# A change to a kernel

A Trainium2 kernel in Tile. Each change is traced through the code before it is run; then its result is given, and at the end why.

## The inputs

The reference program's inputs, by name, type and shape:

~~~text
x: float32 [16, 128, 512]
ctx_1024: float32 [16, 2048, 512]
L0_xattn_wq: float32 [512, 512]
L0_xattn_bq: float32 [512]
L0_xattn_wk: float32 [512, 512]
L0_xattn_bk: float32 [512]
L0_xattn_wv: float32 [512, 512]
L0_xattn_bv: float32 [512]
L0_xattn_wo: float32 [512, 512]
L0_xattn_bo: float32 [512]
L0_attn_in_proj_w: float32 [2048, 512]
L0_attn_conv_w: float32 [1024, 4]
L0_attn_conv_b: float32 [1024]
L0_attn_x_proj_w: float32 [64, 1024]
L0_attn_dt_proj_w: float32 [1024, 32]
L0_attn_dt_proj_b: float32 [1024]
L0_attn_A_log: float32 [1024, 16]
L0_attn_D: float32 [1024]
L0_attn_out_proj_w: float32 [512, 1024]
L0_attn_mlp_w1: float32 [2048, 512]
L0_attn_mlp_b1: float32 [2048]
L0_attn_mlp_w2: float32 [512, 2048]
L0_attn_mlp_b2: float32 [512]
L0_attn_norm1_w: float32 [512]
L0_ffn_cond: float32 [4, 2048, 256]
L0_ffn_mask: float32 [4, 2048]
L0_ffn_W_shared: float32 [512, 512]
L0_ffn_W_expert: float32 [512, 512]
L0_ffn_W_gate: float32 [512, 7]
L0_ffn_bias: float32 [512]
~~~

## The kernel

This version passes the check below. Parts that the changes do not touch are left out, as marked.

~~~python
from contextlib import ExitStack
import concourse.bass as bass
import concourse.tile as tile
from concourse import mybir
from concourse._compat import with_exitstack
from concourse.masks import make_identity
FP = mybir.dt.float32
AF = mybir.ActivationFunctionType
ALU = mybir.AluOpType
AX = mybir.AxisListType
PSUM = bass.MemoryType.PSUM
DRAM = bass.MemoryType.DRAM
P = 128
B, NQ, D, S = 16, 128, 512, 2048
H, HD = 16, 32
KC = D // P
SB = S // 512
DI, DS, DTR = 1024, 16, 32
EC = DI // P
DFF = 2048
FC = DFF // P
GB = 2
GT = GB * NQ
MB = 4
MT = MB * NQ
NE = 7
NH = 4
@with_exitstack
# ... lines 29 to 35 stand in the diff
    def const_in(name, shape):
        t = const.tile(shape, FP, tag=name, name=name)
        nc.gpsimd.dma_start(t, a[name])
        return t
    def row_in(pool, name):
        t = pool.tile([P, D], FP, tag=name, name=name)
        nc.gpsimd.dma_start(t, a[name].partition_broadcast(P))
        return t
    eps5 = const.tile([P, 1], FP, tag="eps5", name="eps5")
# ... lines 45 to 52 stand in the diff
    def moments(pool, dst, src):
        st = pool.tile([P, 6], FP, tag="st", name="st", bufs=4)
        nc.vector.bn_stats(st, src)
        nc.vector.bn_aggr(dst, st)
    def inv_sqrt(dst, src, eps):
        nc.scalar.activation(dst, src, AF.Sqrt, bias=eps)
        nc.vector.reciprocal(dst, dst)
    def mean_square(pool, dst, m):
# ... lines 61 to 145 stand in the diff
                        heads(ps)[:, oc, :],
                        wq[:, kc, oc * P : (oc + 1) * P],
                        xnT[:, kc, :],
                        start=(kc == 0),
                        stop=(kc == KC - 1),
                    )
            qT = pool.tile([P, KC, P], FP, tag="qT", name=f"qT{b}")
            for oc in range(KC):
                nc.scalar.activation(
                    qT[:, oc, :],
                    heads(ps)[:, oc, :],
                    AF.Identity,
                    bias=bq[:, oc : oc + 1],
# ... lines 159 to 535 stand in the diff
        ps_o = es.enter_context(tc.tile_pool(name="ps_o3", bufs=4, space=PSUM))
        ps_g = es.enter_context(tc.tile_pool(name="ps_g", bufs=1, space=PSUM))
        def fcon_in(name, shape):
            t = fcon.tile(shape, FP, tag=name, name=name)
            nc.gpsimd.dma_start(t, a[name])
            return t
        normw = row_in(fcon, "normw")
        b1 = fcon_in("b1", [P, FC])
        w2 = fcon_in("w2", [P, FC, D])
        b2 = row_in(fcon, "b2")
        wsh = fcon_in("wsh", [P, KC, D])
        wex = fcon_in("wex", [P, KC, D])
        wg = fcon_in("wg", [P, KC, NE])
        fbias = row_in(fcon, "fbias")
        ms = fcon.tile([P, B], FP, tag="ms", name="ms")
        mean_square(fcon, ms, mvz)
        inv_sqrt(rstd, ms, eps6)
        def hidden(m):
            zT = pool.tile([P, KC, MT], FP, tag="mT", name="mT", bufs=1)
            for i in range(MB):
                b = m * MB + i
                nc.vector.scalar_tensor_tensor(
                    xr[b], xr[b], rstd[:, b : b + 1], normw, ALU.mult, ALU.mult
                )
                ps = ps_w.tile([P, KC, P], FP, tag="ps", name="ps_mt")
                for kc in range(KC):
                    nc.tensor.transpose(ps[:, kc, :], xr[b][:, kc * P : (kc + 1) * P], ident)
                nc.vector.tensor_copy(zT[:, :, i * NQ : (i + 1) * NQ], ps)
            hs = []
            for fc in range(FC):
                ps = ps_w.tile([P, MT], FP, tag="ps", name="ps_h")
                for kc in range(KC):
                    nc.tensor.matmul(
                        ps,
                        w1[fc // 4][:, kc, (fc % 4) * P : (fc % 4 + 1) * P],
                        zT[:, kc, :],
# ... lines 572 to 574 left out
                t = pool.tile([P, MT], FP, tag="hs", name=f"hs{m}_{fc}", bufs=18)
                nc.scalar.activation(t, ps, AF.Gelu, bias=b1[:, fc : fc + 1])
                hs.append(t)
            return hs
        def second(m, hs):
            x1 = pool.tile([P, MB, D], FP, tag="x1", name="x1", bufs=1)
            nc.sync.dma_start(
                x1, x1d[m * MB : (m + 1) * MB].rearrange("b q d -> q b d")
            )
            mv2 = pool.tile([P, MB, 2], FP, tag="mv2", name="mv2")
            for i in range(MB):
                b = m * MB + i
                ps = ps_o.tile([P, D], FP, tag="o", name="ps_mlp")
                for fc in range(FC):
                    nc.tensor.matmul(
                        ps,
                        hs[fc][:, i * NQ : (i + 1) * NQ],
# ... lines 592 to 595 left out
                nc.gpsimd.tensor_tensor(xr[b], xr[b], b2, ALU.add)
                nc.vector.tensor_tensor(xr[b], xr[b], ps, ALU.add)
                moments(pool, mv2[:, i, :], xr[b])
            r2 = pool.tile([P, MB], FP, tag="r2", name="r2")
            mean_square(pool, r2, mv2)
            inv_sqrt(r2, r2, eps6)
            for i in range(MB):
                b = m * MB + i
                nc.vector.scalar_tensor_tensor(
                    xr[b], xr[b], r2[:, i : i + 1], normw, ALU.mult, ALU.mult
                )
                nc.vector.tensor_tensor(xr[b], xr[b], x1[:, i, :], ALU.add)
                moments(pool, mv2[:, i, :], xr[b])
            r3 = pool.tile([P, MB], FP, tag="r3", name="r3")
            inv_sqrt(r3, mv2[:, :, 1], eps5)
            return mv2, r3
        def experts(m, mv2, r3):
            pg = ps_g.tile([P, MB, NE], FP, tag="g", name="ps_g")
            fT = pool.tile([P, KC, MT], FP, tag="mT", name="fT", bufs=1)
            for i in range(MB):
                b = m * MB + i
                xf = pool.tile([P, D], FP, tag="xf", name="xf")
                nc.vector.tensor_scalar(
                    xf, xr[b], mv2[:, i, 0:1], r3[:, i : i + 1], ALU.subtract, ALU.mult
                )
                ps = ps_w.tile([P, KC, P], FP, tag="ps", name="ps_ft")
                for kc in range(KC):
                    nc.tensor.transpose(ps[:, kc, :], xf[:, kc * P : (kc + 1) * P], ident)
                nc.vector.tensor_copy(fT[:, :, i * NQ : (i + 1) * NQ], ps)
                for kc in range(KC):
                    nc.tensor.matmul(
                        pg[:, i, :],
                        fT[:, kc, i * NQ : (i + 1) * NQ],
# ... lines 629 to 633 left out
            nc.vector.tensor_reduce(gm, pg, AX.X, ALU.max)
            sc = pool.tile([P, MB, 8], FP, tag="sc", name="sc")
            nc.vector.memset(sc, 0.0)
            nc.vector.tensor_tensor(
                sc[:, :, 0:NE], pg, gm.to_broadcast([P, MB, NE]), ALU.subtract
            )
            nc.scalar.activation(sc[:, :, 0:NE], sc[:, :, 0:NE], AF.Exp)
            gs = pool.tile([P, MB, 1], FP, tag="gs", name="gs")
            nc.vector.tensor_reduce(gs, sc[:, :, 0:NE], AX.X, ALU.add)
            nc.vector.reciprocal(gs, gs)
            nc.vector.tensor_tensor(
                sc[:, :, 0:NE], sc[:, :, 0:NE], gs.to_broadcast([P, MB, NE]), ALU.mult
# ... lines 646 to 649 left out
            nc.vector.tensor_tensor(gs, top[:, :, 0:1], top[:, :, 1:2], ALU.add)
            nc.vector.reciprocal(gs, gs)
            nc.vector.tensor_tensor(
                top[:, :, 0:2], top[:, :, 0:2], gs.to_broadcast([P, MB, 2]), ALU.mult
            )
            nc.vector.tensor_tensor(gs, top[:, :, 0:1], top[:, :, 1:2], ALU.add)
            for i in range(MB):
                b = m * MB + i
                cols = slice(i * NQ, (i + 1) * NQ)
                pe = ps_o.tile([P, D], FP, tag="o", name="ps_e")
                psh = ps_o.tile([P, D], FP, tag="o", name="ps_sh")
                for ps, w in ((pe, wex), (psh, wsh)):
                    for kc in range(KC):
                        nc.tensor.matmul(
                            ps, fT[:, kc, cols], w[:, kc, :], start=(kc == 0), stop=(kc == KC - 1)
                        )
                r = pool.tile([P, D], FP, tag="res", name="res")
                nc.gpsimd.tensor_tensor(xr[b], xr[b], fbias, ALU.add)
                nc.vector.scalar_tensor_tensor(r, pe, gs[:, i, :], xr[b], ALU.mult, ALU.add)
                nc.vector.tensor_tensor(r, r, psh, ALU.add)
                nc.sync.dma_start(out[b], r)
        hs = hidden(0)
        for m in range(B // MB):
            norms = second(m, hs)
            if m + 1 < B // MB:
                hs = hidden(m + 1)
            experts(m, *norms)
def _layout(x, ctx_1024, **w):
    import numpy as np
    def rows(m):
        return m.reshape(-1, P, m.shape[1]).transpose(1, 0, 2)
    def chan(v):
        return v.reshape(-1, P).T
    def quarters(m):
        return np.stack([rows(m[:, i * 512 : (i + 1) * 512]) for i in range(4)])
    xa = {k[len("L0_xattn_") :]: v for k, v in w.items() if k.startswith("L0_xattn_")}
    sm = {k[len("L0_attn_") :]: v for k, v in w.items() if k.startswith("L0_attn_")}
# ... lines 687 to 732 left out
~~~

## The check

Each version is built for the chip and then run in the instruction-level simulator with its race detector on. The run must end, and the outputs must be finite and agree with the reference within bounds. A version can fail by a data race, a semaphore race, a deadlock, NaN or inf, wrong values, a read of memory that it has not written, or a refusal by the build. The simulator fills memory that was never written with NaN and refuses most reads of bytes that still belong to an earlier tile. Tile gives a tile its slot at its first write; tiles of one tag take their slots in the order in which the code first writes them, while other ready work may be reordered; a deadlock over slots is found when the kernel is built. The race detector takes semaphore waits and drains, with what follows from them, as order. Queue order serves between TensorE's matmuls and transposes, except in the row-tile case below; on another engine it does not order a compute instruction's write after an earlier compute instruction's read, whatever the distance. It also counts as data races, when nothing orders them, two engines on one PSUM bank and 32-partition quadrant, reads included; two matmuls from different row tiles of one tiling mode into one bank and quadrant; and two Pool instructions in which different Q7 cores both read or both write the same 16 partitions, the cores being counted from each operand's start partition. A wait on an engine's compute instruction covers its earlier compute instructions. Most reads of SBUF or PSUM bytes last written under another tensor's name are refused, padding included.

## Change 1, to the kernel above

~~~diff
--- before.py
+++ after.py
@@ -29,7 +29,6 @@
 def perceiver_layer(ctx: ExitStack, tc: tile.TileContext, a: dict, out: bass.AP):
     nc = tc.nc
     const = ctx.enter_context(tc.tile_pool(name="const", bufs=1))
-    wpool = ctx.enter_context(tc.tile_pool(name="wpool", bufs=4))
     dram = ctx.enter_context(tc.tile_pool(name="dram", bufs=1, space=DRAM))
     ident = const.tile([P, P], FP, tag="ident", name="ident")
     make_identity(nc, ident)
@@ -45,8 +44,9 @@
     nc.gpsimd.memset(eps5, 1e-5)
     eps6 = const.tile([P, 1], FP, tag="eps6", name="eps6")
     nc.gpsimd.memset(eps6, 1e-6)
-    xr = [const.tile([P, D], FP, tag=f"xr{b}", name=f"xr{b}") for b in range(B)]
     x1d = dram.tile([B, NQ, D], FP, tag="x1d", name="x1d")
+    zd = dram.tile([B, NQ, D], FP, tag="zd", name="zd")
+    bcd = dram.tile([B // GB, 2 * DS, GT], FP, tag="bcd", name="bcd")
     mv = const.tile([P, B, 2], FP, tag="mv", name="mv")
     rstd = const.tile([P, B], FP, tag="rstd", name="rstd")
     mvz = const.tile([P, B, 2], FP, tag="mvz", name="mvz")
@@ -61,85 +61,171 @@
         n = m.shape[1]
         nc.vector.tensor_tensor(dst, m[:, :, 0], m[:, :, 0], ALU.mult)
         nc.vector.tensor_tensor(dst, dst, m[:, :, 1], ALU.add)
-    def weights(name):
-        ts = []
-        for i in range(4):
-            t = wpool.tile([P, KC, 512], FP, tag="w8", name=f"{name}{i}")
-            nc.sync.dma_start(t, a[name][i])
-            ts.append(t)
-        return ts
+    def inv_sqrt_in_place(pool, dst, src, eps):
+        v = pool.tile([P, 1], FP, tag="rv", name="rv")
+        y = pool.tile([P, 1], FP, tag="ry", name="ry")
+        t = pool.tile([P, 1], FP, tag="rt", name="rt")
+        nc.vector.tensor_scalar_add(v, src, eps)
+        nc.scalar.activation(y, v, AF.Ln)
+        nc.scalar.activation(y, y, AF.Exp, scale=-0.5)
+        nc.vector.scalar_tensor_tensor(t, y, v, y, ALU.mult, ALU.mult)
+        nc.vector.tensor_scalar(t, t, -0.5, 1.5, ALU.mult, ALU.add)
+        nc.vector.tensor_tensor(dst, y, t, ALU.mult)
+    NG = B // GB
+    NU = B * SB * 4
+    LAG = 22
     with ExitStack() as es:
+        acon = es.enter_context(tc.tile_pool(name="acon", bufs=1))
         pool = es.enter_context(tc.tile_pool(name="att", bufs=2))
-        ps_s = es.enter_context(tc.tile_pool(name="ps_s", bufs=1, space=PSUM))
-        ps_w = es.enter_context(tc.tile_pool(name="ps_w", bufs=3, space=PSUM))
-        ps_a = es.enter_context(tc.tile_pool(name="ps_a", bufs=1, space=PSUM))
-        acon = es.enter_context(tc.tile_pool(name="acon", bufs=1))
+        ssm = es.enter_context(tc.tile_pool(name="ssm", bufs=2))
+        psum = es.enter_context(tc.tile_pool(name="psum", bufs=1, space=PSUM))
         es.enter_context(tc.manual_schedule())
-        bq = acon.tile([P, KC], FP, tag="bq", name="bq")
-        nc.gpsimd.dma_start(bq, a["bq"])
-        bk = acon.tile([P, KC], FP, tag="bk", name="bk")
-        nc.gpsimd.dma_start(bk, a["bk"])
-        bv = acon.tile([P, KC], FP, tag="bv", name="bv")
-        nc.gpsimd.dma_start(bv, a["bv"].rearrange("(c p) -> p c", p=P))
+        def acon_in(name, shape, src=None):
+            t = acon.tile(shape, FP, tag=name, name=name)
+            nc.gpsimd.dma_start(t, a[name] if src is None else src)
+            return t
+        banks = psum.tile([P, 4, 512], FP, tag="s", name="banks")
+        avp = psum.tile([P, 4, P], FP, tag="av", name="avp")
+        hst = psum.tile([P, NH, GT], FP, tag="h", name="hst")
+        kvp = psum.tile([P, 512], FP, tag="kv", name="kvp")
+        wk = acon.tile([P, KC, 512], FP, tag="wk", name="wk")
+        wv = acon.tile([P, KC, 512], FP, tag="wv", name="wv")
+        bq = acon_in("bq", [P, KC])
+        bk = acon_in("bk", [P, KC])
+        bv = acon_in("bv", [P, KC], a["bv"].rearrange("(c p) -> p c", p=P))
         bo = row_in(acon, "bo")
         scale = float(HD) ** -0.5
         nc.vector.tensor_scalar_mul(bq, bq, scale)
-        NU = B * SB * 4
+        ctx_t, kts, vts, qts, prs, pts, avs, stats, xts, wq_t, wo_t = ({} for _ in range(11))
+        def heads(ps):
+            return ps.rearrange("p (k q) -> p k q", q=P)
+        def load_ctx(g):
+            t = pool.tile([P, KC, 512], FP, tag="ctx", name=f"ctx{g}")
+            nc.sync.dma_start(t, a["ctxT"][g // SB, g % SB])
+            ctx_t[g] = t
+        def load_w(i, b):
+            t = pool.tile([P, KC, 512], FP, tag="wqo", name=f"wqo{i}_{b}", bufs=1)
+            nc.sync.dma_start(t, a["wqkvo"][i])
+            return t
+        def load_x(b):
+            t = pool.tile([P, D], FP, tag="x", name=f"x{b}", bufs=6)
+            nc.sync.dma_start(t, a["x"][b])
+            xts[b] = t
         def split(u):
             return u // 16, u // 4 % 4, u % 4
-        ctx_t, kts, vts, qts, pss, prs, pts, avp, avs, stats = ({} for _ in range(10))
-        def load_ctx(g):
-            t = pool.tile([P, KC, 512], FP, tag="ctx", name=f"ctx{g}", bufs=3)
-            nc.sync.dma_start(t, a["ctxT"][g // SB, g % SB])
-            ctx_t[g] = t
-        def ps_tile(name):
-            return ps_w.tile([P, 512], FP, tag="ps", name=name)
-        def heads(ps):
-            return ps.rearrange("p (k q) -> p k q", q=P)
         def k_mm(u):
-            ps = ps_tile("ps_k")
             hg = u % 4
             for kc in range(KC):
                 nc.tensor.matmul(
-                    ps,
+                    kvp,
                     wk[:, kc, hg * P : (hg + 1) * P],
                     ctx_t[u // 4][:, kc, :],
                     start=(kc == 0),
                     stop=(kc == KC - 1),
                 )
-            return ps
-        def k_out(u, ps):
+        def k_out(u):
             hg = u % 4
-            t = pool.tile([P, 512], FP, tag="kt", name=f"kt{u}", bufs=3)
-            nc.scalar.activation(t, ps, AF.Identity, bias=bk[:, hg : hg + 1])
+            t = pool.tile([P, 512], FP, tag="kt", name=f"kt{u}")
+            nc.vector.tensor_scalar(t, kvp, bk[:, hg : hg + 1], None, ALU.add)
             kts[u] = t
-        def v_mm(g, c):
-            ps = ps_tile("ps_v")
-            for kc in range(KC):
+        def v_mm(u):
+            hg = u % 4
+            for c in range(4):
+                for kc in range(KC):
+                    nc.tensor.matmul(
+                        kvp[:, c * P : (c + 1) * P],
+                        ctx_t[u // 4][:, kc, c * P : (c + 1) * P],
+                        wv[:, kc, hg * P : (hg + 1) * P],
+                        start=(kc == 0),
+                        stop=(kc == KC - 1),
+                    )
+        def v_out(u):
+            t = pool.tile([P, 512], FP, tag="v", name=f"v{u}", bufs=3)
+            nc.scalar.copy(t, kvp)
+            vts[u] = t
+        def scores(u):
+            b, sb, hg = split(u)
+            for j in range(4):
+                rows = slice(j * HD, (j + 1) * HD)
                 nc.tensor.matmul(
-                    ps,
-                    ctx_t[g][:, kc, c * P : (c + 1) * P],
-                    wv[:, kc, :],
-                    start=(kc == 0),
-                    stop=(kc == KC - 1),
-                )
-            return ps
-        def v_out(g, c, ps):
-            t = pool.tile([P, D], FP, tag="v", name=f"v{g}_{c}", bufs=9)
-            nc.vector.tensor_copy(t, ps)
-            vts[g, c] = t
-        def queries(b):
+                    banks[:, j, :], qts[b][rows, hg, :], kts[u][rows, :], start=True, stop=True
+                )
+            del kts[u]
+        def maxima(u):
+            b, sb, hg = split(u)
+            for j in (0, 2):
+                nc.vector.tensor_reduce(
+                    stats[b][0][:, sb, hg * 4 + j : hg * 4 + j + 2],
+                    banks[:, j : j + 2, :],
+                    AX.X,
+                    ALU.max,
+                    negate=True,
+                )
+        def exps(u):
+            b, sb, hg = split(u)
+            nm, sm = stats[b]
+            pr = pool.tile([P, 4, 512], FP, tag="pr", name=f"pr{u}", bufs=1)
+            for j in range(4):
+                h = hg * 4 + j
+                nc.scalar.activation(
+                    pr[:, j, :],
+                    banks[:, j, :],
+                    AF.Exp,
+                    bias=nm[:, sb, h : h + 1],
+                    accum_out=sm[:, sb, h : h + 1],
+                )
+            prs[u] = pr
+        def turn(u, i):
+            ps = heads(banks[:, i, :])
+            for j in range(4):
+                nc.tensor.transpose(ps[:, j, :], prs[u][:, j, i * P : (i + 1) * P], ident)
+            pT = pool.tile([P, 4, P], FP, tag="pT", name="pT", bufs=4)
+            if i % 2 == 0:
+                nc.vector.tensor_copy(pT, ps)
+            else:
+                nc.scalar.copy(pT, ps)
+            pts[u, i] = pT
+        def weighted(u):
+            b, sb, hg = split(u)
+            for i in range(4):
+                for j in range(4):
+                    nc.tensor.matmul(
+                        avp[j * HD : (j + 1) * HD, hg, :],
+                        vts[u][:, i * P + j * HD : i * P + (j + 1) * HD],
+                        pts[u, i][:, j, :],
+                        start=(i == 0),
+                        stop=(i == 3),
+                    )
+            for i in range(4):
+                del pts[u, i]
+            del vts[u], prs[u]
+            if hg == 3:
+                t = pool.tile([P, 4, P], FP, tag="avs", name=f"avs{b}_{sb}", bufs=5)
+                nc.scalar.copy(t, avp)
+                avs[b, sb] = t
+        def normal(b):
+            x = xts[b]
+            moments(pool, mv[:, b, :], x)
+            inv_sqrt_in_place(pool, rstd[:, b : b + 1], mv[:, b, 1:2], 1e-5)
             xn = pool.tile([P, D], FP, tag="xn", name="xn", bufs=1)
             nc.vector.tensor_scalar(
-                xn, xr[b], mv[:, b, 0:1], rstd[:, b : b + 1], ALU.subtract, ALU.mult
-            )
-            nc.gpsimd.tensor_tensor(xr[b], xr[b], bo, ALU.add)
-            ps = ps_tile("ps_xt")
+                xn, x, mv[:, b, 0:1], rstd[:, b : b + 1], ALU.subtract, ALU.mult
+            )
+            nc.gpsimd.tensor_tensor(x, x, bo, ALU.add)
+            xts[b, "n"] = xn
+            nm = pool.tile([P, SB, H], FP, tag="nm", name=f"nm{b}")
+            sm = pool.tile([P, SB, H], FP, tag="sm", name=f"sm{b}")
+            stats[b] = nm, sm
+        def turned(b, ps):
+            xn = xts.pop((b, "n"))
             for kc in range(KC):
                 nc.tensor.transpose(heads(ps)[:, kc, :], xn[:, kc * P : (kc + 1) * P], ident)
             xnT = pool.tile([P, KC, P], FP, tag="xnT", name="xnT", bufs=1)
             nc.vector.tensor_copy(xnT, heads(ps))
-            ps = ps_tile("ps_q")
+            xts[b, "t"] = xnT
+        def queries(b, ps):
+            xnT = xts.pop((b, "t"))
+            wq = wq_t.pop(b)
             for oc in range(KC):
                 for kc in range(KC):
                     nc.tensor.matmul(
@@ -159,377 +245,323 @@
                     scale=scale,
                 )
             qts[b] = qT
-            nm = pool.tile([P, SB, H], FP, tag="nm", name=f"nm{b}")
-            sm = pool.tile([P, SB, H], FP, tag="sm", name=f"sm{b}")
-            stats[b] = nm, sm
-        def scores(u):
-            b, sb, hg = split(u)
-            ps = ps_s.tile([P, 4, 512], FP, tag="s", name="ps_scores")
-            for j in range(4):
-                rows = slice(j * HD, (j + 1) * HD)
-                nc.tensor.matmul(
-                    ps[:, j, :], qts[b][rows, hg, :], kts[u][rows, :], start=True, stop=True
-                )
-            del kts[u]
-            pss[u] = ps
-        def maxima(u):
-            b, sb, hg = split(u)
-            nc.vector.tensor_reduce(
-                stats[b][0][:, sb, hg * 4 : (hg + 1) * 4], pss[u], AX.X, ALU.max, negate=True
-            )
-        def exps(u):
-            b, sb, hg = split(u)
+        def joined(b):
             nm, sm = stats[b]
-            pr = pool.tile([P, 4, 512], FP, tag="pr", name=f"pr{u}")
-            for j in range(4):
-                h = hg * 4 + j
-                nc.scalar.activation(
-                    pr[:, j, :],
-                    pss[u][:, j, :],
-                    AF.Exp,
-                    bias=nm[:, sb, h : h + 1],
-                    accum_out=sm[:, sb, h : h + 1],
-                )
-            prs[u] = pr
-            del pss[u]
-        def turn(u, i):
-            ps = ps_tile("ps_pt")
-            for j in range(4):
-                nc.tensor.transpose(
-                    heads(ps)[:, j, :], prs[u][:, j, i * P : (i + 1) * P], ident
-                )
-            pT = pool.tile([P, 4, P], FP, tag="pT", name="pT", bufs=8)
-            if i % 2 == 0:
-                nc.scalar.copy(pT, heads(ps))
-            else:
-                nc.vector.tensor_copy(pT, heads(ps))
-            pts[u, i] = pT
-        def weighted(u):
-            b, sb, hg = split(u)
-            if hg == 0:
-                avp[u // 4] = ps_a.tile([P, 4, P], FP, tag="av", name="av")
-            av = avp[u // 4]
-            for i in range(4):
-                for j in range(4):
-                    cols = slice(hg * P + j * HD, hg * P + (j + 1) * HD)
-                    nc.tensor.matmul(
-                        av[j * HD : (j + 1) * HD, hg, :],
-                        vts[u // 4, i][:, cols],
-                        pts[u, i][:, j, :],
-                        start=(i == 0),
-                        stop=(i == 3),
-                    )
-            for i in range(4):
-                del pts[u, i]
-            if hg == 3:
-                t = pool.tile([P, 4, P], FP, tag="avs", name=f"avs{b}_{sb}", bufs=6)
-                nc.scalar.copy(t, av)
-                avs[b, sb] = t
-        def joined(b):
-            nm, sm = stats.pop(b)
             lo = pool.tile([P, 1, H], FP, tag="lo", name="lo")
-            nc.vector.tensor_reduce(
-                lo.rearrange("p a h -> p (a h)"), nm.rearrange("p s h -> p h s"), AX.X, ALU.min
-            )
+            flat = lo.rearrange("p a h -> p (a h)")
+            nc.vector.tensor_reduce(flat, nm.rearrange("p s h -> p h s"), AX.X, ALU.min)
             nc.vector.tensor_tensor(nm, lo.to_broadcast([P, SB, H]), nm, ALU.subtract)
             nc.scalar.activation(nm, nm, AF.Exp)
             nc.vector.tensor_tensor(sm, sm, nm, ALU.mult)
-            nc.vector.tensor_reduce(
-                lo.rearrange("p a h -> p (a h)"), sm.rearrange("p s h -> p h s"), AX.X, ALU.add
-            )
+            nc.vector.tensor_reduce(flat, sm.rearrange("p s h -> p h s"), AX.X, ALU.add)
             nc.vector.reciprocal(lo, lo)
             nc.vector.tensor_tensor(nm, nm, lo.to_broadcast([P, SB, H]), ALU.mult)
-            fx = pool.tile([P, SB * H, HD], FP, tag="fx", name="fx", bufs=1)
-            nc.gpsimd.tensor_copy(
-                fx, nm.rearrange("p s h -> p (s h)").unsqueeze(2).to_broadcast([P, SB * H, HD])
-            )
-            return fx.rearrange("p h d -> p (h d)")
-        def factors(fx, sb):
-            ps = ps_tile("ps_f")
+        fxs = {}
+        def spread_out(b, sb):
+            fx = pool.tile([P, H, HD], FP, tag="fx", name="fx")
+            nc.gpsimd.tensor_copy(fx, stats[b][0][:, sb, :].unsqueeze(2).to_broadcast([P, H, HD]))
+            fxs[b, sb] = fx.rearrange("p h d -> p (h d)")
+        def scaled(b, sb, ps):
+            fx = fxs.pop((b, sb))
             for hg in range(4):
-                k = sb * 4 + hg
-                nc.tensor.transpose(heads(ps)[:, hg, :], fx[:, k * P : (k + 1) * P], ident)
-            return ps
-        def scaled(b, sb, ps, aT):
+                nc.tensor.transpose(heads(ps)[:, hg, :], fx[:, hg * P : (hg + 1) * P], ident)
             t = avs.pop((b, sb))
             if sb == 0:
+                aT = pool.tile([P, KC, P], FP, tag="aT", name="aT", bufs=1)
+                avs[b] = aT
                 nc.vector.tensor_tensor(aT, t, heads(ps), ALU.mult)
             else:
                 nc.vector.tensor_tensor(t, t, heads(ps), ALU.mult)
-                nc.gpsimd.tensor_tensor(aT, aT, t, ALU.add)
-        def attended(b, aT):
-            ps = ps_tile("ps_o")
+                nc.gpsimd.tensor_tensor(avs[b], avs[b], t, ALU.add)
+        def attended(b, ps):
+            aT, wo, x = avs.pop(b), wo_t.pop(b), xts[b]
             for kc in range(KC):
                 nc.tensor.matmul(
                     ps, aT[:, kc, :], wo[:, kc, :], start=(kc == 0), stop=(kc == KC - 1)
                 )
-            nc.vector.tensor_tensor(xr[b], xr[b], ps, ALU.add)
-            nc.sync.dma_start(x1d[b], xr[b])
-            moments(pool, mv[:, b, :], xr[b])
-        nc.sync.dma_start(xr[0], a["x"][0])
-        ws = []
-        for i in range(4):
-            ws.append(wpool.tile([P, KC, 512], FP, tag="w8", name=f"wqkvo{i}"))
-        wq, wk, wv, wo = ws
+            nc.vector.tensor_tensor(x, x, ps, ALU.add)
+            nc.sync.dma_start(x1d[b], x)
+            moments(pool, mv[:, b, :], x)
+            inv_sqrt_in_place(pool, rstd[:, b : b + 1], mv[:, b, 1:2], 1e-5)
+        xproj = acon_in("xproj", [P, EC, DTR + 2 * DS])
+        dtproj = acon_in("dtproj", [DTR, DI])
+        convw = acon_in("convw", [P, EC, 4])
+        convb = acon_in("convb", [P, EC])
+        dtb = acon_in("dtb", [P, EC])
+        dskip = acon_in("dskip", [P, EC])
+        aneg = acon_in("alog", [P, EC, DS])
+        zTs, xas, zss, xds, bcs, dts, wts, ysum, ys, wts_in = ({} for _ in range(10))
+        def bt(t):
+            return t.rearrange("p (b t) -> p b t", b=GB)
+        def load_win(g, i):
+            t = ssm.tile([P, KC, P], FP, tag="ws", name=f"win{g}_{i}", bufs=4)
+            nc.sync.dma_start(t, a["win"][i // 4][:, :, (i % 4) * P : (i % 4 + 1) * P])
+            wts_in[g, i] = t
+        def load_wout(g, i, ec):
+            t = ssm.tile([P, KC, P], FP, tag="ws", name=f"wout{g}_{i}_{ec}", bufs=4)
+            nc.sync.dma_start(t.rearrange("p a b -> p (a b)"), a["wout"][:, ec, :])
+            wts_in[g, i, ec] = t.rearrange("p a b -> p (a b)")
+        def normed(b):
+            x = xts[b]
+            nc.vector.tensor_scalar(
+                x, x, mv[:, b, 0:1], rstd[:, b : b + 1], ALU.subtract, ALU.mult
+            )
+        def z_turned(b, ps):
+            g, i = divmod(b, GB)
+            if i == 0:
+                zTs[g] = ssm.tile([P, KC, GT], FP, tag="zT", name=f"zT{g}", bufs=1)
+            for kc in range(KC):
+                nc.tensor.transpose(heads(ps)[:, kc, :], xts[b][:, kc * P : (kc + 1) * P], ident)
+            nc.scalar.copy(zTs[g][:, :, i * NQ : (i + 1) * NQ], heads(ps))
+        def in_proj(g, i, ps):
+            w = wts_in.pop((g, i))
+            for kc in range(KC):
+                nc.tensor.matmul(
+                    ps, w[:, kc, :], zTs[g][:, kc, :], start=(kc == 0), stop=(kc == KC - 1)
+                )
+        def x_part(g, ec, ps):
+            ps = ps[:, 0:GT]
+            in_proj(g, ec, ps)
+            t = ssm.tile([P, GT], FP, tag="xa", name=f"xa{g}_{ec}", bufs=10)
+            nc.scalar.activation(
+                t, ps, AF.Identity, bias=convb[:, ec : ec + 1], scale=convw[:, ec, 3:4]
+            )
+            for k in (2, 1, 0):
+                s = 3 - k
+                nc.vector.scalar_tensor_tensor(
+                    bt(t)[:, :, s:],
+                    bt(ps)[:, :, 0 : NQ - s],
+                    convw[:, ec, k : k + 1],
+                    bt(t)[:, :, s:],
+                    ALU.mult,
+                    ALU.add,
+                )
+            xas[g, ec] = t
+        def z_part(g, ec, ps):
+            ps = ps[:, 0:GT]
+            in_proj(g, EC + ec, ps)
+            t = ssm.tile([P, GT], FP, tag="zs", name=f"zs{g}_{ec}", bufs=16)
+            nc.scalar.copy(t, ps)
+            zss[g, ec] = t
+        def silus(g, ts):
+            for ec in range(EC):
+                nc.scalar.activation(ts[g, ec], ts[g, ec], AF.Silu)
+            nc.scalar.preload_act_table_set("natural_log_exp_and_others")
+        def x_proj(g, ps):
+            ps = ps[0 : DTR + 2 * DS, 0:GT]
+            for ec in range(EC):
+                nc.tensor.matmul(
+                    ps, xproj[:, ec, :], xas[g, ec], start=(ec == 0), stop=(ec == EC - 1)
+                )
+            xd = ssm.tile([DTR + 2 * DS, GT], FP, tag="xd", name=f"xd{g}")
+            nc.vector.tensor_copy(xd, ps)
+            nc.sync.dma_start(bcd[g], xd[DTR:, :])
+            xds[g] = xd
+        def load_bc(g, q):
+            for base in (0, DS):
+                t = ssm.tile([P, NH, GT], FP, tag="bc", name=f"bc{g}_{q}_{base}", bufs=8)
+                rows = bcd[g, base + q * NH : base + (q + 1) * NH, :]
+                nc.sync.dma_start(
+                    t.rearrange("p n t -> p (n t)"),
+                    rows.rearrange("n t -> (n t)").partition_broadcast(P),
+                )
+                bcs[g, q, base > 0] = t
+        def dt_first(g, ec, ps):
+            ps = ps[:, 0:GT]
+            nc.tensor.matmul(
+                ps, dtproj[:, ec * P : (ec + 1) * P], xds[g][0:DTR, :], start=True, stop=True
+            )
+            e = ssm.tile([P, GT], FP, tag="e", name="e", bufs=1)
+            nc.scalar.activation(e, ps, AF.Abs, bias=dtb[:, ec : ec + 1])
+            nc.scalar.activation(e, e, AF.Exp, scale=-1.0)
+            dt = ssm.tile([P, GT], FP, tag="dt", name="dt")
+            nc.vector.tensor_scalar(dt, ps, dtb[:, ec : ec + 1], 0.0, ALU.add, ALU.max)
+            u = ssm.tile([P, GT], FP, tag="u", name="u", bufs=1)
+            nc.gpsimd.tensor_scalar(u, e, 1.0, 1.0, ALU.mult, ALU.add)
+            dts[g, ec] = dt, e, u
+        def dt_second(g, ec):
+            dt, e, u = dts[g, ec]
+            nc.vector.scalar_tensor_tensor(e, u, 1.0, e, ALU.subtract, ALU.subtract)
+            nc.scalar.activation(u, u, AF.Ln)
+            nc.gpsimd.tensor_tensor(dt, dt, e, ALU.subtract)
+            nc.gpsimd.tensor_tensor(dt, dt, u, ALU.add)
+            dx = ssm.tile([P, GT], FP, tag="dx", name="dx")
+            nc.gpsimd.tensor_tensor(dx, dt, xas[g, ec], ALU.mult)
+            dts[g, ec] = dt, dx
+        def inputs(g, r):
+            ec, q = divmod(r, 4)
+            w = ssm.tile([P, NH, GT], FP, tag="w", name="w", bufs=3)
+            dx = dts[g, ec][1]
+            nc.gpsimd.tensor_tensor(
+                w, dx.unsqueeze(1).to_broadcast([P, NH, GT]), bcs[g, q, False], ALU.mult
+            )
+            wts[g, r] = w
+        def decays(g, r):
+            ec, q = divmod(r, 4)
+            dt = dts[g, ec][0]
+            nc.vector.memset(hst.rearrange("p n (b t) -> p (n b) t", b=GB)[:, :, 0:1], 0.0)
+            for i in range(NH):
+                n = q * NH + i
+                nc.scalar.activation(
+                    bt(hst[:, i, :])[:, :, 1:], bt(dt)[:, :, 1:], AF.Exp, scale=aneg[:, ec, n : n + 1]
+                )
+            if q == 0:
+                y = ssm.tile([P, GT], FP, tag="y", name="y")
+                nc.scalar.activation(y, xas[g, ec], AF.Copy, scale=dskip[:, ec : ec + 1])
+                ys[g, ec] = y
+        def scan(g, r):
+            ec, q = divmod(r, 4)
+            w = wts.pop((g, r))
+            flat = hst.rearrange("p n t -> p (n t)")
+            nc.vector.tensor_tensor_scan(
+                flat, flat, w.rearrange("p n t -> p (n t)"), 0.0, ALU.mult, ALU.add
+            )
+            nc.vector.tensor_tensor(w, hst, bcs[g, q, True], ALU.mult)
+            if q == 0:
+                s = ssm.tile([P, 2, GT], FP, tag="ysum", name="ysum", bufs=1)
+                nc.gpsimd.tensor_tensor(s, w[:, 0:2, :], w[:, 2:4, :], ALU.add)
+                ysum[g, ec] = s
+            else:
+                s = ysum[g, ec]
+                nc.gpsimd.tensor_tensor(s, s, w[:, 0:2, :], ALU.add)
+                nc.gpsimd.tensor_tensor(s, s, w[:, 2:4, :], ALU.add)
+            if q == 3:
+                y = ys.pop((g, ec))
+                nc.gpsimd.tensor_tensor(y, y, s[:, 0, :], ALU.add)
+                nc.gpsimd.tensor_tensor(y, y, s[:, 1, :], ALU.add)
+                nc.gpsimd.tensor_tensor(zss[g, ec], y, zss[g, ec], ALU.mult)
+                del ysum[g, ec], xas[g, ec], dts[g, ec]
+        def projected(g, i, ps):
+            b = g * GB + i
+            x = xts.pop(b)
+            for ec in range(EC):
+                nc.tensor.matmul(
+                    ps,
+                    zss[g, ec][:, i * NQ : (i + 1) * NQ],
+                    wts_in.pop((g, i, ec)),
+                    start=(ec == 0),
+                    stop=(ec == EC - 1),
+                )
+                if ec + 4 < EC:
+                    load_wout(g, i, ec + 4)
+            nc.vector.tensor_tensor(x, x, ps, ALU.add)
+            moments(pool, mvz[:, b, :], x)
+            nc.sync.dma_start(zd[b], x)
+        early, late, loads = ({} for _ in range(3))
+        def put(where, u, f):
+            where.setdefault(u, []).append(f)
+        for b in range(B):
+            s = 16 * b
+            if b:
+                put(loads, s - 8, lambda b=b: load_x(b))
+                put(loads, s - 8, lambda b=b: wq_t.update({b: load_w(0, b)}))
+                put(early, s - 6, lambda b=b: normal(b))
+                put(late, s - 5, lambda ps, b=b: turned(b, ps))
+                put(late, s - 4, lambda ps, b=b: queries(b, ps))
+            e = s + 16
+            put(loads, e - 2, lambda b=b: wo_t.update({b: load_w(3, b)}))
+            put(early, e + 1, lambda b=b: joined(b))
+            for sb in range(SB):
+                put(early, e + 1 + sb, lambda b=b, sb=sb: spread_out(b, sb))
+                put(late, e + 2 + sb, lambda ps, b=b, sb=sb: scaled(b, sb, ps))
+            put(late, e + 6, lambda ps, b=b: attended(b, ps))
+            put(early, e + 7, lambda b=b: normed(b))
+            put(late, e + 8, lambda ps, b=b: z_turned(b, ps))
+        for g in range(NG):
+            p = 32 * (g + 1)
+            for ec in range(EC):
+                put(loads, p + 7 + ec, lambda g=g, ec=ec: load_win(g, ec))
+                put(loads, p + 7 + ec, lambda g=g, ec=ec: load_win(g, EC + ec))
+                put(late, p + 9 + ec, lambda ps, g=g, ec=ec: x_part(g, ec, ps))
+                put(late, p + 9 + ec, lambda ps, g=g, ec=ec: z_part(g, ec, ps))
+            put(early, p + 17, lambda g=g: silus(g, xas))
+            put(late, p + 18, lambda ps, g=g: x_proj(g, ps))
+            for q in range(4):
+                put(loads, p + 19 + q, lambda g=g, q=q: load_bc(g, q))
+            put(early, p + 19, lambda g=g: silus(g, zss))
+            s = p + LAG
+            for ec in range(EC):
+                put(late, s - 3 + 4 * ec, lambda ps, g=g, ec=ec: dt_first(g, ec, ps))
+                put(early, s - 2 + 4 * ec, lambda g=g, ec=ec: dt_second(g, ec))
+            for i in range(GB):
+                for ec in range(4):
+                    put(loads, s + 32 + 2 * i, lambda g=g, i=i, ec=ec: load_wout(g, i, ec))
+                put(late, s + 33 + 2 * i, lambda ps, g=g, i=i: projected(g, i, ps))
+        load_x(0)
         nc.sync.dma_start(wk, a["wqkvo"][1])
         load_ctx(0)
         nc.sync.dma_start(wv, a["wqkvo"][2])
-        nc.sync.dma_start(wq, a["wqkvo"][0])
-        load_ctx(1)
-        nc.sync.dma_start(wo, a["wqkvo"][3])
-        for b in range(1, B):
-            nc.sync.dma_start(xr[b], a["x"][b])
-        k_out(0, k_mm(0))
-        for c in range(4):
-            v_out(0, c, v_mm(0, c))
-        moments(pool, mv[:, 0, :], xr[0])
-        inv_sqrt(rstd[:, 0:1], mv[:, 0:1, 1], eps5)
-        bvx = pool.tile([P, KC, P], FP, tag="fx", name="bvx", bufs=1)
+        wo = load_w(3, -1)
+        nc.scalar.preload_act_table_set("natural_log_exp_and_others")
+        nc.scalar.activation(aneg, aneg, AF.Exp)
+        nc.vector.tensor_scalar_mul(aneg, aneg, -1.0)
+        bvx = pool.tile([P, KC, P], FP, tag="fx", name="bvx")
         nc.vector.tensor_copy(bvx, bv.unsqueeze(2).to_broadcast([P, KC, P]))
-        ps = ps_tile("ps_b")
+        k_mm(0)
+        k_out(0)
+        v_mm(0)
+        v_out(0)
+        ps = banks[:, 0, :]
         for kc in range(KC):
             nc.tensor.matmul(ps, bvx[:, kc, :], wo[:, kc, :], start=(kc == 0), stop=(kc == KC - 1))
         nc.vector.tensor_tensor(bo, bo, ps, ALU.add)
-        queries(0)
-        for b in range(1, B):
-            moments(pool, mv[:, b, :], xr[b])
-        inv_sqrt(rstd[:, 1:], mv[:, 1:, 1], eps5)
-        joint = None
-        for u in range(NU + 7):
-            at = u % 16
-            live, prev = u < NU, 1 <= u <= NU
-            if live and u % 4 == 0 and u // 4 + 2 < B * SB:
+        wq_t[0] = load_w(0, 0)
+        load_ctx(1)
+        normal(0)
+        turned(0, banks[:, 1, :])
+        queries(0, banks[:, 2, :])
+        last = 32 * NG + LAG + 32 + 4
+        for u in range(last):
+            live = u < NU
+            for f in loads.get(u, ()):
+                f()
+            if u % 4 == 3 and u // 4 + 2 < B * SB:
                 load_ctx(u // 4 + 2)
             if live:
                 scores(u)
-            if 2 <= u < NU + 2:
-                weighted(u - 2)
+            if 1 <= u <= NU:
+                weighted(u - 1)
             if live:
                 maxima(u)
-            if prev:
-                turn(u - 1, 0)
-                turn(u - 1, 1)
             if u + 1 < NU:
-                ps = k_mm(u + 1)
+                k_mm(u + 1)
+            for f in early.get(u, ()):
+                f()
             if live:
                 exps(u)
             if u + 1 < NU:
-                k_out(u + 1, ps)
-            if prev:
-                turn(u - 1, 2)
-                turn(u - 1, 3)
-            if live and u // 4 + 1 < B * SB:
-                v_out(u // 4 + 1, u % 4, v_mm(u // 4 + 1, u % 4))
-            done = u // 16 - 1
-            if done >= 0:
-                if at == 1:
-                    joint = joined(done)
-                    aT = pool.tile([P, KC, P], FP, tag="aT", name="aT", bufs=1)
-                elif at in (2, 3, 4, 5):
-                    scaled(done, at - 2, factors(joint, at - 2), aT)
-                elif at == 6:
-                    attended(done, aT)
-            if at == 12 and u // 16 + 1 < B:
-                queries(u // 16 + 1)
-    win = weights("win")
+                k_out(u + 1)
+            if live:
+                for i in range(4):
+                    turn(u, i)
+            g, r = divmod(u - 32 - LAG, 32)
+            scans = 0 <= g < NG
+            if scans:
+                decays(g, r)
+            for i, f in enumerate(late.get(u, ())):
+                f(banks[:, i % 4, :])
+            if u + 1 < NU:
+                v_mm(u + 1)
+            if scans:
+                scan(g, r)
+            g, r = divmod(u + 1 - 32 - LAG, 32)
+            if 0 <= g < NG:
+                inputs(g, r)
+            if u + 1 < NU:
+                v_out(u + 1)
     with ExitStack() as es:
-        pool = es.enter_context(tc.tile_pool(name="ssm", bufs=2))
-        mcon = es.enter_context(tc.tile_pool(name="mcon", bufs=1))
-        ps_w = es.enter_context(tc.tile_pool(name="ps_w2", bufs=3, space=PSUM))
-        ps_h = es.enter_context(tc.tile_pool(name="ps_h", bufs=2, space=PSUM))
-        ps_y = es.enter_context(tc.tile_pool(name="ps_y", bufs=1, space=PSUM))
-        def mcon_in(name, shape):
-            t = mcon.tile(shape, FP, tag=name, name=name)
-            nc.gpsimd.dma_start(t, a[name])
-            return t
-        xproj = mcon_in("xproj", [P, EC, DTR + 2 * DS])
-        dtproj = mcon_in("dtproj", [DTR, DI])
-        convw = mcon_in("convw", [P, EC, 4])
-        convb = mcon_in("convb", [P, EC])
-        dtb = mcon_in("dtb", [P, EC])
-        dskip = mcon_in("dskip", [P, EC])
-        aneg = mcon_in("alog", [P, EC, DS])
-        wout = mcon_in("wout", [P, EC, D])
-        nc.scalar.activation(aneg, aneg, AF.Exp)
-        nc.vector.tensor_scalar_mul(aneg, aneg, -1.0)
-        sel = mcon.tile([DTR + 2 * DS, 2 * DS, P], FP, tag="sel", name="sel")
-        nc.vector.tensor_copy(
-            sel,
-            ident[0 : DTR + 2 * DS, DTR : DTR + 2 * DS]
-            .unsqueeze(2)
-            .to_broadcast([DTR + 2 * DS, 2 * DS, P]),
-        )
-        inv_sqrt(rstd, mv[:, :, 1], eps5)
-        def bt(t):
-            return t.rearrange("p (b t) -> p b t", b=GB)
-        def project(g):
-            zT = pool.tile([P, KC, GT], FP, tag="zT", name="zT", bufs=1)
-            xa, zs = [], []
-            xd = pool.tile([DTR + 2 * DS, GT], FP, tag="xd", name="xd")
-            def normed(i):
-                b = g * GB + i
-                nc.vector.tensor_scalar(
-                    xr[b], xr[b], mv[:, b, 0:1], rstd[:, b : b + 1], ALU.subtract, ALU.mult
-                )
-                ps = ps_w.tile([P, KC, P], FP, tag="ps", name="ps_zt")
-                for kc in range(KC):
-                    nc.tensor.transpose(ps[:, kc, :], xr[b][:, kc * P : (kc + 1) * P], ident)
-                nc.scalar.copy(zT[:, :, i * NQ : (i + 1) * NQ], ps)
-            def in_proj(ec):
-                ps = ps_w.tile([P, GT], FP, tag="ps", name="ps_in")
-                for kc in range(KC):
-                    nc.tensor.matmul(
-                        ps,
-                        win[ec // 4][:, kc, (ec % 4) * P : (ec % 4 + 1) * P],
-                        zT[:, kc, :],
-                        start=(kc == 0),
-                        stop=(kc == KC - 1),
-                    )
-                return ps
-            def x_part(ec):
-                ps = in_proj(ec)
-                xp = pool.tile([P, GB, NQ + 3], FP, tag="xp", name="xp")
-                nc.gpsimd.memset(xp[:, :, 0:3], 0.0)
-                nc.scalar.copy(xp[:, :, 3:], bt(ps))
-                t = pool.tile([P, GT], FP, tag="xa", name=f"xa{g}_{ec}", bufs=16)
-                nc.vector.tensor_scalar(
-                    bt(t), xp[:, :, 0:NQ], convw[:, ec, 0:1], convb[:, ec : ec + 1], ALU.mult, ALU.add
-                )
-                for k in range(1, 4):
-                    nc.vector.scalar_tensor_tensor(
-                        bt(t), xp[:, :, k : k + NQ], convw[:, ec, k : k + 1], bt(t), ALU.mult, ALU.add
-                    )
-                xa.append(t)
-            def z_part(ec):
-                t = pool.tile([P, GT], FP, tag="zs", name=f"zs{g}_{ec}", bufs=16)
-                nc.scalar.copy(t, in_proj(EC + ec))
-                zs.append(t)
-            def silus():
-                for t in xa + zs:
-                    nc.scalar.activation(t, t, AF.Silu)
-                nc.scalar.preload_act_table_set("natural_log_exp_and_others")
-                ps = ps_w.tile([DTR + 2 * DS, GT], FP, tag="ps", name="ps_xp")
-                for ec in range(EC):
-                    nc.tensor.matmul(
-                        ps, xproj[:, ec, :], xa[ec], start=(ec == 0), stop=(ec == EC - 1)
-                    )
-                nc.vector.tensor_copy(xd, ps)
-            units = [lambda i=i: normed(i) for i in range(GB)]
-            units += [lambda ec=ec: x_part(ec) for ec in range(EC)]
-            units += [lambda ec=ec: z_part(ec) for ec in range(EC)]
-            units += [silus]
-            return units, xa, zs, xd
-        def spread(g, xd, q):
-            both = []
-            for base in (0, DS):
-                t = pool.tile([P, NH, GT], FP, tag="bc", name=f"bc{g}_{q}_{base}", bufs=8)
-                for i in range(0, NH, 2):
-                    ps = ps_w.tile([P, 2, GT], FP, tag="ps", name="ps_bc")
-                    for k in range(2):
-                        nc.tensor.matmul(
-                            ps[:, k, :],
-                            sel[:, base + q * NH + i + k, :],
-                            xd,
-                            start=True,
-                            stop=True,
-                        )
-                    nc.scalar.copy(t[:, i : i + 2, :], ps)
-                both.append(t)
-            return both
-        def steps(xd, xa, ec):
-            ps = ps_w.tile([P, GT], FP, tag="ps", name="ps_dt")
-            nc.tensor.matmul(
-                ps, dtproj[:, ec * P : (ec + 1) * P], xd[0:DTR, :], start=True, stop=True
-            )
-            e = pool.tile([P, GT], FP, tag="e", name="e")
-            nc.scalar.activation(e, ps, AF.Abs, bias=dtb[:, ec : ec + 1])
-            nc.scalar.activation(e, e, AF.Exp, scale=-1.0)
-            dt = pool.tile([P, GT], FP, tag="dt", name="dt")
-            nc.vector.tensor_scalar(dt, ps, dtb[:, ec : ec + 1], 0.0, ALU.add, ALU.max)
-            u = pool.tile([P, GT], FP, tag="u", name="u")
-            nc.vector.tensor_scalar_add(u, e, 1.0)
-            nc.vector.scalar_tensor_tensor(e, u, 1.0, e, ALU.subtract, ALU.subtract)
-            nc.gpsimd.tensor_tensor(dt, dt, e, ALU.subtract)
-            nc.scalar.activation(u, u, AF.Ln)
-            nc.gpsimd.tensor_tensor(dt, dt, u, ALU.add)
-            dx = pool.tile([P, GT], FP, tag="dx", name="dx")
-            nc.gpsimd.tensor_tensor(dx, dt, xa[ec], ALU.mult)
-            return dt, dx
-        def scan(dt, dx, xa, zs, bc, ec, after):
-            py = ps_y.tile([P, GT], FP, tag="y", name="ps_y")
-            for q in range(DS // NH):
-                h = ps_h.tile([P, NH, GT], FP, tag="h", name="ps_h")
-                flat = h.rearrange("p n t -> p (n t)")
-                nc.vector.memset(
-                    h.rearrange("p n (b t) -> p (n b) t", b=GB)[:, :, 0:1], 0.0
-                )
-                for i in range(NH):
-                    n = q * NH + i
-                    nc.scalar.activation(
-                        bt(h[:, i, :])[:, :, 1:], bt(dt)[:, :, 1:], AF.Exp, scale=aneg[:, ec, n : n + 1]
-                    )
-                w = pool.tile([P, NH, GT], FP, tag="w", name="w", bufs=4)
-                nc.gpsimd.tensor_tensor(
-                    w, dx.unsqueeze(1).to_broadcast([P, NH, GT]), bc[q][0], ALU.mult
-                )
-                wf = w.rearrange("p n t -> p (n t)")
-                nc.vector.tensor_tensor_scan(flat, flat, wf, 0.0, ALU.mult, ALU.add)
-                nc.vector.tensor_tensor(w, h, bc[q][1], ALU.mult)
-                for i in range(NH):
-                    n = q * NH + i
-                    nc.tensor.matmul(
-                        py, ident, w[:, i, :], start=(n == 0), stop=(n == DS - 1)
-                    )
-                after(q)
-            t = pool.tile([P, GT], FP, tag="yt", name="yt")
-            nc.vector.scalar_tensor_tensor(
-                t, xa[ec], dskip[:, ec : ec + 1], py, ALU.mult, ALU.add
-            )
-            nc.vector.tensor_tensor(zs[ec], t, zs[ec], ALU.mult)
-        def projected(g, zs, i):
-            b = g * GB + i
-            ps = ps_w.tile([P, D], FP, tag="ps", name="ps_out")
-            for ec in range(EC):
-                nc.tensor.matmul(
-                    ps,
-                    zs[ec][:, i * NQ : (i + 1) * NQ],
-                    wout[:, ec, :],
-                    start=(ec == 0),
-                    stop=(ec == EC - 1),
-                )
-            nc.vector.tensor_tensor(xr[b], xr[b], ps, ALU.add)
-            moments(pool, mvz[:, b, :], xr[b])
-        NG = B // GB
-        left = []
-        es.enter_context(tc.manual_schedule(engines={mybir.EngineType.Activation}))
-        units, xa, zs, xd = project(0)
-        for unit in units:
-            unit()
-        bc = [spread(0, xd, q) for q in range(DS // NH)]
-        cur = steps(xd, xa, 0)
-        for g in range(NG):
-            units, nxa, nzs, nxd = project(g + 1) if g + 1 < NG else ([], None, None, None)
-            units = left + units
-            nbc = []
-            for ec in range(EC):
-                n = -(-len(units) // (EC - 1))
-                for unit in units[ec * n : (ec + 1) * n]:
-                    unit()
-                if ec + 1 < EC:
-                    nxt = steps(xd, xa, ec + 1)
-                elif g + 1 < NG:
-                    nxt = steps(nxd, nxa, 0)
-                def after(q):
-                    if ec == EC - 1 and g + 1 < NG:
-                        nbc.append(spread(g + 1, nxd, q))
-                scan(*cur, xa, zs, bc, ec, after)
-                cur = nxt
-            left = [lambda g=g, zs=zs, i=i: projected(g, zs, i) for i in range(GB)]
-            xa, zs, xd, bc = nxa, nzs, nxd, nbc
-        for unit in left:
-            unit()
-    w1 = weights("w1")
-    with ExitStack() as es:
+        wpool = es.enter_context(tc.tile_pool(name="wpool", bufs=4))
+        w1 = []
+        for i in range(4):
+            t = wpool.tile([P, KC, 512], FP, tag="w8", name=f"w1{i}")
+            nc.sync.dma_start(t, a["w1"][i])
+            w1.append(t)
+        xpool = es.enter_context(tc.tile_pool(name="xpool", bufs=1))
+        xr = []
+        for b in range(B):
+            t = xpool.tile([P, D], FP, tag=f"xr{b}", name=f"xr{b}")
+            nc.sync.dma_start(t, zd[b])
+            xr.append(t)
         pool = es.enter_context(tc.tile_pool(name="ffn", bufs=2))
         fcon = es.enter_context(tc.tile_pool(name="fcon", bufs=1))
         ps_w = es.enter_context(tc.tile_pool(name="ps_w3", bufs=3, space=PSUM))
~~~

### Trace

1. Hunks in order.
 - Hunk 1 drops the global `wpool`.
 - Hunk 2 drops `xr` and adds DRAM tiles `zd` and `bcd`.
 - Hunk 3 replaces `weights` with `inv_sqrt_in_place` (tags rv, ry, rt). It fuses attention and scan under one `manual_schedule`, with fixed PSUM tiles `banks`, `avp`, `hst`, `kvp`. Tag `x` gets 6 buffers, `wqo` 1, `pr` 1, `pT` 4, `v` 3, `avs` 5.
 - Hunk 4 adds `joined`, `spread_out`, `scaled` and the SSM pieces (`ws` 4, `xa` 10, `zs` 16, `bc` 8, `w` 3), then the `early`/`late`/`loads` tables. It reloads `w1` and `xr` at the start of the FFN.

2. PSUM space. `banks` is 4×512 fp32, 4 banks; `avp` 1; `hst` 4×256×4 = 4096 B, 2 banks; `kvp` 1. The sum is 8, which fits exactly. The FFN pools open after these close.

3. SBUF space, bytes per partition, small tiles padded to 32.
 - const: 512+32+32+128+64+128 = 896.
 - acon: wk+wv 16384, biases 96, bo 2048, xproj 2048, dtproj 4096, convw 128, three vectors 96, alog 512 = 25408.
 - att: st 128, rv/ry/rt 192, ctx 16384, wqo 8192, x 12288, kt 4096, v 6144, pr 8192, pT 8192, avs 10240, xn 2048, nm+sm 1024, xnT 2048, qT 4096, lo 128, fx 4096, aT 2048 = 89536.
 - ssm: zT 4096, ws 8192, xa 10240, zs 16384, xd 2048, bc 32768, e 1024, dt 2048, u 1024, dx 2048, w 12288, y 2048, ysum 2048 = 96256.
 - Total 212096. The Trainium skill's SBUF page gives about 208 KiB usable, 212992. It fits with less than 900 B left, which is thin.

4. Slots of `ws`. Does the load at p+9 ask for a slot too early? Loads at p+7 and p+8 fill all 4 slots (win0, 8, 1, 9). At p+9 `load_win` wants win0's slot, whose reader `x_part(0)` is traced later, in `late` of p+9. The order is held per engine (the old code named `engines={Activation}`), so only the sync queue stalls. `x_part(0)` needs win0, `zT` (`z_turned` at p+8) and a bank, none of which comes from a later sync DMA. `load_ctx` at p+11 waits behind similar loads, but its tile is first needed at p+15. No cycle results, provided the order is per engine. The wout loads start at p+54, after win's last use at p+48 for the next group, and inside `projected` each refill follows the matmul that frees a slot.

5. Slots of `x`. `load_x(6)` is at u=88; x0 is last used by `projected` at 87 and its store to `zd`. `load_x(7)` is at 104, x1 ends at 89; `load_x(8)` is at 120, x2 ends at 119. All are freed in earlier program text.

6. Single-buffer `wqo`: wo(-1), read by the bias matmul, then wq(0). For b=1, wq loads at 8 and is read at 12; wo(0) loads at 14 and is read at 22; wq(2) loads at 24. Closed.

7. Remaining tags.
 - ctx: at u=3 ctx2 takes ctx0's slot, last read by `v_mm(3)` in unit 2.
 - pT: `weighted(u-1)` precedes `turn(u, i)`.
 - avs: (b+1,0) is the fifth at e+4; (b,0) is freed at e+2.
 - xa: next group's ec=7 at p+48 takes xa(g,5), last read by `decays` at p+42.
 - bc: `load_bc(g+1,0)` at p+51, last scan with q=0 at p+50; q=3 at p+54 against p+53.
 - fx: allocated at e+1+sb, read at e+2+sb, two live.
 - zs: two groups of 8; group g ends at p+57, g+2 starts at p+73.
 - dt, dx: the tile two back is finished. None of these waits on later text.

8. Row tiles. `dt_first` has K=32 at row tile 0 and may write bank 3, where `scores` later writes from row tile 3. ACT `Abs` and the DVE `tensor_scalar` read the bank between, and `scores` must wait for both, so the matmuls are ordered by semaphores. Before `dt_first`, `scores` is followed by `exps`, the transposes and their copies. Closed.

9. Accumulation bits. `v_mm` runs four groups one after another in `kvp`; each `start` clears bits, not data, and no finished group accumulates again. In `weighted` the four open groups lie in four quadrants of `avp`, which the Trainium skill's PSUM page calls independent.

10. `hst`. The memset zeroes column 0 of each 128-long segment and the exps fill 1:. The scan takes one PSUM input and one SBUF input and resets per sample and state. `scan` then reads `hst` and `bcs`; Pool touches `w`, `s`, `y` and `zss`, all in SBUF. No unwritten byte is read.

11. Values. Convolution: tap 3 through `scale`, then taps 2, 1, 0 with shifts 1, 2, 3, matching the former padded form. Softplus keeps max(x,0) − ((u−1)−e) + ln u. The Newton step is y(1.5−0.5vy²). The residual uses normalised x, as before. The y sum plus `dskip`·xa, times silu(z), equals the former. `silus(xas)` at p+17 precedes `x_proj` at p+18; z at p+19 precedes its first use at p+25.

12. DRAM. `bcd[g]` is written at p+18 and read at p+19. The same queue would not order them; the completion wait comes from dependency tracking on the DRAM tile. The same holds for `zd[b]` before `xr`.

13. Ends. The last `projected` calls are at 311 and 313 with `last` = 314. `weighted` ends at 256. The dictionaries unpack 11, 10 and 3 names correctly.

14. Operands. `AF.Copy` with a pointer scale and `tensor_scalar` with `None` as second scalar are new forms. A multiply or copy on ScalarE takes a [P,1] scale, and nothing printed forbids either.

15. Weighing. No certain fault appears. The riskiest access is the `ws` load at p+9 into a slot read later in the text; `in_proj` at p+9, on another engine, frees it. The thin SBUF margin comes next. The forecast is that the version passes.

Verdict before the run: it passes the check (chance of passing: 77 in 100).

### Result

The version passed the check. It also gave the right result on a Trainium2 chip.

## Why change 1 passed

A near version deadlocked:

~~~text
DeadlockException: Deadlock detected!
Tile x6_8085 (needed by I-8086, InstDMACopy from kernel.py::112) is waiting for a slot of tag 'x' of pool 'att' (bufs=6); all of that tag's slots are held by x0_118, x1_571, x2_1871, x3_3202, x4_4735, x5_6314.
If the tiles on a line above must be live at the same time, raise bufs= for their tag or give some of them another tag.
  line 761, in kernel: with tile.TileContext(nc) as tc:
~~~

From that version to this one:

~~~diff
--- before.py
+++ after.py
@@ -454,5 +454,5 @@
             s = 16 * b
             if b:
-                put(loads, s - 11, lambda b=b: load_x(b))
+                put(loads, s - 8, lambda b=b: load_x(b))
                 put(loads, s - 8, lambda b=b: wq_t.update({b: load_w(0, b)}))
                 put(early, s - 6, lambda b=b: normal(b))
~~~

The place that the near version broke is tag `x` of pool `att`, with 6 slots. `x6` takes the slot of `x0`, whose last users are in `projected`: `nc.vector.tensor_tensor(x, x, ps, ALU.add)`, `moments` and `nc.sync.dma_start(zd[b], x)`. For group 0, p = 32 and s = 54, so `projected` for `x0` is called at u = 87. `put(loads, s - 8, lambda b=b: load_x(b))` loads `x6` at 96 − 8 = 88, one trip later. In general `x(2g+6)` loads at 32g + 88 against 32g + 87, and `x(2g+7)` at 32g + 104 against 32g + 89.

With `s - 11` the load of `x6` came at u = 85. The message shows exactly that: `x6_8085` waits while `x0` to `x5` hold all six slots. The likely cycle is on the sync queue, kept in program order by `manual_schedule`. The load waits for `x0`, whose release needs the `load_wout` transfers of u = 86 and the `zd` store of u = 87, both issued later on that same queue. The message names the tag and its holders, not this pair. The deciding rule comes from the message and the code: a slot's last use must not depend on work queued behind the load that waits for it.

The trace in hindsight. Step 5 decided it: it pairs the load at 88 with the last use at 87, and the near version's deadlock confirms that this pair matters. Step 8 is false in one detail: `dt_first` "may write bank 3". It shares its trip with at most one `late` entry put before it (`turned`, `scaled` or an earlier group's `projected`), so it gets index 0 or 1 and never bank 3; the ordering argument still holds. Step 1 says that hunk 4 adds `joined` and `scaled`; both existed before, and the hunk rewrites them. Step 15 ranks the `ws` load as riskiest, but the x6 load is the place the near run shows to break. Step 4 rested on a guess that order is held per engine, and step 14 on nothing printed forbidding the forms. The pass settles both for this code, and the thin margin of step 3, whose total recounts correctly.

To carry over. When a software-pipelined Tile kernel under `manual_schedule` moves a load into a rotating tag, compute the trip of the old tile's last use and of the new load. Then check that no transfer the release needs, stores of the old tile included, is issued behind that load on its queue.
